# A change to a kernel

A Trainium2 kernel in raw Bass for eight cores. Each change is traced through the code before it is run; then its result is given, and at the end why.

## The inputs

From the reference program:

~~~python
kernel_name = 'mk_xattn_ffn_d2_seqx_r8_8f30dc'
~~~

The reference program's inputs, by name, type and shape, before any split over the cores:

~~~text
x: float32 [8, 128, 512]
ctx_4096: float32 [8, 128, 512]
mask_Bx1x4096_ff1: float32 [8, 1, 512]
mask_1x1xSxS2_ff0: float32 [1, 1, 128, 128]
L0_xattn_Wq: float32 [64, 128]
L0_xattn_bq: float32 [64]
L0_xattn_Wk: float32 [64, 128]
L0_xattn_bk: float32 [64]
L0_xattn_Wv: float32 [64, 128]
L0_xattn_bv: float32 [64]
L0_xattn_Wo: float32 [128, 64]
L0_xattn_bo: float32 [128]
L0_ffn_w_gate: float32 [1376, 512]
L0_ffn_w_up: float32 [1376, 512]
L0_ffn_w_down: float32 [512, 1376]
L1_xattn_Wq: float32 [4096, 512]
L1_xattn_Wk: float32 [1024, 512]
L1_xattn_Wv: float32 [1024, 512]
L1_xattn_Wo: float32 [512, 4096]
L1_xattn_q_norm_w: float32 [128]
L1_xattn_k_norm_w: float32 [128]
L1_ffn_w12: float32 [1024, 512]
L1_ffn_b12: float32 [1024]
L1_ffn_w3: float32 [512, 512]
L1_ffn_b3: float32 [512]
~~~

## The kernel

This version passes the check below. Parts that the changes do not touch are left out, as marked.

~~~python
from contextlib import ExitStack
import concourse.bass as bass
from concourse import mybir
F32 = mybir.dt.float32
FR = mybir.dt.float32r
ACT = mybir.ActivationFunctionType
ALU = mybir.AluOpType
AX_X = mybir.AxisListType.X
CORES = 8
P = 128
D = 512
KC = D // P
EPS = 1e-5
H0, DH0 = 8, 8
E0 = H0 * DH0
STACK = 32
NPATCH = D // P
MASKED = -1e30
KVH, GROUP, HD = 8, 4, 128
INTER = 1376
NBLK = -(-INTER // D)
LASTW = INTER - (NBLK - 1) * D
STREAM = (["k0", "k1", "v0", "g0", "u0", "g1", "u1", "d0", "g2", "u2", "d1", "d2", "v1", "q0", "q1"]
          + [n for g in range(2, KVH) for n in ([f"q{g}"] + [f"o{g - 3}"] * (g > 2))]
          + [f"o{g}" for g in range(KVH - 3, KVH)] + ["G", "U", "D"])
AT = {name: i for i, name in enumerate(STREAM)}
WHOLE = ("k0", "k1", "v0", "v1")
WIDTH = {"g2": LASTW, "u2": LASTW}
PARTS = {"d2": -(-LASTW // P)}
STAGES, SPLITS = 10, 4
UNSPLIT = WHOLE + ("g0", "u0", "q0", "G", "U", "D")
SPLIT = [n for n in STREAM if n not in UNSPLIT]
SPLIT_AT = {name: i for i, name in enumerate(SPLIT)}
SPLIT_PARTS = {name: 2 if name[0] == "o" else PARTS.get(name, KC) for name in SPLIT}
UNITS = [(name, a, min(a + 2, SPLIT_PARTS[name])) for name in SPLIT for a in range(0, SPLIT_PARTS[name], 2)]
def done_count(name, part=None):
    return max(i + 1 for i, (n, a, b) in enumerate(UNITS) if n == name and (part is None or a <= part < b))
def used(name):
    return AT[name] + 1
def turned_parts(n):
    return n + 1 + (n >= NBLK - 1)
DOWN = ["d0", "d1", "d2"]
GATE = ["g0", "g1", "g2"]
UP = ["u0", "u1", "u2"]
HALF = D // 2
BIAS_STEPS = (3, 4, 5)
STEPS = KVH + 3
AHEAD = (1, 1, 1, 2, 2, 2, 2, 1, 1, 0, 0)
def units_ahead(s):
    at = SPLIT_AT["q3"] + sum(AHEAD[:s])
    return sum(name in SPLIT[at:at + AHEAD[s]] for name, _, _ in UNITS)
def share(n, i, of):
    return n * (i + 1) // of - n * i // of
FILL = 16
def wait(eng, sem, value):
    if value > 0:
        eng.wait_ge(sem, value)
def build(nc, A, out):
    with ExitStack() as ctx:
        def alloc(stack):
            return lambda name, shape, dt=F32: stack.enter_context(nc.sbuf_tensor(name, shape, dt))
        ps = ctx.enter_context(nc.psum_tensor("ps", [P, 8, 512], F32))
        g_ = alloc(ctx)
        with nc.sbuf_tensor("stage", [P, STAGES, KC, D], F32) as stage:
# ... lines 65 to 68 left out
        xn = g_("xn", [P, D])
# ... lines 70 to 72 left out
        ctxT = g_("ctxT", [P, KC, P])
# ... lines 74 to 90 left out
        with ExitStack() as l0:
            a_ = alloc(l0)
            ctx_nat = a_("ctx_nat", [P, D])
            wst = a_("wst", [P, 4, P])
            stack_col = a_("stack_col", [P, 6])
            q_sel = a_("q_sel", [P, 1])
            q_bias = a_("q_bias", [P, 2])
            wv0 = a_("wv0", [P, E0])
            bv0 = a_("bv0", [P, E0])
            sel_f32 = a_("sel_f32", [2, STACK * 4])
            sel_rows = a_("sel_rows", [2, STACK * 4], FR)
            mask_row = a_("mask_row", [1, D])
            mask_step = a_("mask_step", [1, D])
            key_ones = a_("key_ones", [2, D])
            key_rows = a_("key_rows", [2, D], FR)
            q_stack = a_("q_stack", [P, 2, D])
            k_stack = a_("k_stack", [P, 2, D])
            v_aug = a_("v_aug", [P, NPATCH, H0, STACK])
            neg_pad = a_("neg_pad", [P, 2, 4, P])
            pT0 = a_("pT0", [P, 4, 2, 4, P])
            o_raw = a_("o_raw", [P, 2, 4, P])
            rden0 = a_("rden0", [P, 2, 4 * GROUP])
            o_tile = a_("o_tile", [P, NPATCH, E0])
            gel = a_("gel", [P, 2, P])
            gel_masked = a_("gel_masked", [P, 2, P])
            wo0 = a_("wo0", [P, 2, P])
            bo_row = a_("bo_row", [1, P])
            mask_g = a_("mask_g", [P, 2, P])
            zeros = a_("zeros", [P, D], mybir.dt.bfloat16)
        with ExitStack() as l1:
            a_ = alloc(l1)
# ... lines 122 to 144 left out
        names = """x_in wst_in early_in ctxT_in ctx_in value_in late_in att_in out_written
            ident_zero ident_ready const_ready zeros_ready
            chunk_used
            stats_ready mean_ready var_ready ln_rstd xn_ready ln_turned hT_ready hT_hi_ready hT_lo_ready hi_ready lo_ready q_eps_ready
            sel_zero sel_built sel_ready ones_built key_ready wst_ready q_sel_ready q_bias_ready mask_step_ready
            mask_ready factor_ready k_stack_done q_stack_done k_stack_ready q_stack_ready q_max_ready
            v0_done v0_ready vaug_zero vaug_ready neg_zero s0_done max0_ready max_turned st0_done exp0_ready pv0_done
            o_raw_ready o_raw_turned rden0_ready o0_ready oT0_done gelu_ready gel_ready wo0_done half0_ready x_ready
            k_copied v_copied ksq_ready ksum_ready kvar_ready krstd_ready knorm_ready kT_done kT_copied
            half_done silu_ready gated_ready g_turned gT_ready gT_hi_ready gT_lo_ready
            sq_ready qsum_ready qvar_ready rq_ready qnorm_ready q_turned qT_ready
            s_done masked_ready negmax_ready exp_ready rden_ready pn_ready p_turned pT_ready
            pv_done oT_ready oT_hi_ready oT_lo_ready
            bias_hi_ready bias_lo_ready""".split()
        S = {n: ctx.enter_context(nc.semaphore(n)) for n in names}
        w_in = [ctx.enter_context(nc.semaphore(f"w_in{i}")) for i in range(STAGES)]
        K0_BANK, Q0_BANK, V0_BANK = 4, 6, 3
        S_BANKS = 0, 2, 4, 2
        MAX_BANKS = 0, 2
        ST_BANKS = 0, 4, 2, 0
        PV0_BANKS, TURN0_BANKS = (4, 2), (5, 3)
        KV_BANKS = 6, 7, 6, 6
        LN_BANKS = 4, 5
        GT_BANK, DOWN_BANK = 6, 7
        KT_BANKS = 4, 5
        G1T_BANKS = 6, 4
        QT_BANK, S_BANK, PT_BANK, OT_BANK, WO_BANK = 2, 3, 4, 5, 6
        def pair_cols(q):
            return slice(2 * P * q, 2 * P * (q + 1))
        def tiles(bank):
            return ps[:, bank:bank + 2, :].rearrange("p a (s n) -> p a s n", n=P)
        def heads(bank, n=GROUP):
            return ps[:, bank].rearrange("p (h d) -> p h d", h=n)
        def slot_of(name):
            return AT[name] % STAGES
        def chunk_in(eng, name):
            eng.wait_ge(w_in[slot_of(name)], 16 * (AT[name] // STAGES + 1))
        block = ctx.enter_context(nc.Block())
        @block.sync
        def _(sp):
            sp.dma_start(x[:], A["x"]).then_inc(S["x_in"], 16)
            sp.dma_start(wst[:], A["wst"]).then_inc(S["wst_in"], 16)
            sp.dma_start(ctx_nat[:], A["ctx"]).then_inc(S["ctx_in"], 16)
            sp.dma_start(wv0[:], A["wv0"]).then_inc(S["ctx_in"], 16)
            sp.dma_start(bv0[:], A["bv0"].partition_broadcast(P)).then_inc(S["value_in"], 16)
            sp.dma_start(norm_w[:, 0:2], A["norm_w"]).then_inc(S["late_in"], 16)
            sp.dma_start(bo_row[:], A["bo0"].rearrange("d o -> o d")).then_inc(S["late_in"], 16)
            sp.dma_start(ctxT[:], A["ctxT"]).then_inc(S["ctxT_in"], 16)
            def chunk_load(c):
                name = STREAM[c]
                if c >= STAGES:
                    sp.wait_ge(S["chunk_used"], c - STAGES + 1)
                n, w = PARTS.get(name, KC), WIDTH.get(name, D)
                sp.dma_start(stage[:, slot_of(name), 0:n, :w], A["weights"][c, :, 0:n, :w])\
                  .then_inc(w_in[slot_of(name)], 16)
            for c in range(STAGES):
                chunk_load(c)
            for c in range(STAGES, len(STREAM)):
                if STREAM[c] == "q0":
                    sp.wait_ge(S["half0_ready"], 2)
                    sp.dma_start(mask1[:], A["mask1"]).then_inc(S["att_in"], 16)
                    sp.dma_start(bias_in[:], A["bias"]).then_inc(S["att_in"], 16)
                chunk_load(c)
            sp.wait_ge(S["x_ready"], 3)
            sp.dma_start(out, x[:]).then_inc(S["out_written"], 16)
            sp.wait_ge(S["out_written"], 16)
        @block.gpsimd
        def _(pool):
            V = nc.gpsimd
            V.memset(neghalf[:], -0.5).then_inc(S["const_ready"], 1)
            V.memset(zeros[:], 0.0).then_inc(S["zeros_ready"], 1)
            V.memset(key_ones[:], 1.0).then_inc(S["ones_built"], 1)
            V.memset(sel_f32[:], 0.0).then_inc(S["sel_zero"], 1)
            V.memset(ident[:], 0.0).then_inc(S["ident_zero"], 1)
            V.memset(ones[:], 1.0).then_inc(S["const_ready"], 1)
            V.memset(v_aug[:], 0.0).then_inc(S["vaug_zero"], 1)
            pool.wait_ge(S["sel_zero"], 1)
            V.affine_select(out=sel_f32[:].rearrange("p (h c) -> p h c", c=STACK),
                            in_=sel_f32[:].rearrange("p (h c) -> p h c", c=STACK),
                            compare_op=ALU.not_equal, fill=1.0, base=-3 * DH0,
                            pattern=[[0, 4], [1, STACK]], channel_multiplier=-1).then_inc(S["sel_built"], 1)
            pool.wait_ge(S["ident_zero"], 1)
            V.affine_select(out=ident[:], in_=ident[:], compare_op=ALU.not_equal, fill=1.0, base=0,
                            pattern=[[-1, P]], channel_multiplier=1).then_inc(S["ident_ready"], 1)
            def ln_power(i):
                pool.wait_ge(S["var_ready"], i + 1)
                V.tensor_tensor(rstd[:], vareps[:], neghalf[:, 0:1], ALU.pow).then_inc(S["ln_rstd"], 1)
            pool.wait_ge(S["const_ready"], 2)
            pool.wait_ge(S["wst_in"], 16)
            V.memset(wst[:].rearrange("p m (h c) -> p m h c", c=STACK)[:, 1::2, :, DH0:3 * DH0], 0.0)\
             .then_inc(S["wst_ready"], 1)
            ln_power(0)
            V.memset(neg_pad[:], 0.0).then_inc(S["neg_zero"], 1)
            pool.wait_ge(S["vaug_zero"], 1)
            V.memset(v_aug[:, :, :, DH0:DH0 + 1], 1.0).then_inc(S["vaug_ready"], 1)
            ln_power(1)
            pool.wait_ge(S["k_copied"], 2)
            V.tensor_tensor(k_norm[:], k_raw[:], k_raw[:], ALU.mult).then_inc(S["ksq_ready"], 1)
            pool.wait_ge(S["kvar_ready"], 1)
            V.tensor_tensor(krstd[:], kvar[:], neghalf[:], ALU.pow).then_inc(S["krstd_ready"], 1)
            pool.wait_ge(S["krstd_ready"], 1)
            V.tensor_tensor(k_norm[:], k_raw[:], krstd[:].unsqueeze(2).broadcast_to([P, KVH, HD]), ALU.mult)\
             .then_inc(S["knorm_ready"], 1)
            for s in range(STEPS):
                if s < KVH:
                    pool.wait_ge(S["qvar_ready"], s + 1)
                    V.tensor_tensor(rq[:], qvar[:], neghalf[:, 0:GROUP], ALU.pow).then_inc(S["rq_ready"], 1)
                if 1 <= s <= KVH:
                    g = s - 1
                    pool.wait_ge(S["rden_ready"], g + 1)
                    V.tensor_tensor(prob[:, g % 2], prob[:, g % 2],
                                    rden[:, g % 2].unsqueeze(2).broadcast_to([P, GROUP, P]), ALU.mult)\
                     .then_inc(S["pn_ready"], 1)
                if s in BIAS_STEPS:
                    i = BIAS_STEPS.index(s)
                    cols = slice(i * D, (i + 1) * D)
                    pool.wait_ge(S["bias_hi_ready"], i + 1)
                    V.tensor_tensor(bias_lo[:, cols], bias_in[:, cols], bias_hi[:, cols].bitcast(F32), ALU.subtract)\
                     .then_inc(S["bias_lo_ready"], 1)
            ln_power(3)
        @block.scalar
        def _(act):
            def copy(o, i):
                return nc.scalar.activation(o, i, ACT.Copy)
            high_units = iter(UNITS)
            def hi(n):
                for _ in range(n):
# ... lines 272 to 275 left out
                    s, w = SPLIT_AT[name] % SPLITS, WIDTH.get(name, D)
                    copy(w_hi[:, s, a:b, :w], stage[:, slot_of(name), a:b, :w]).then_inc(S["hi_ready"], 1)
            act.dma_start(mask_row[:], A["mask"]).then_inc(S["early_in"], 16)
            act.dma_start(stack_col[:], A["stack_col"]).then_inc(S["early_in"], 16)
            mask_pairs = A["mask"].rearrange("o (q a n) -> o a q n", q=2, a=2)
            act.dma_start(mask_g[0:E0], mask_pairs[0, 0].partition_broadcast(E0)).then_inc(S["late_in"], 16)
            act.dma_start(mask_g[E0:P], mask_pairs[0, 1].partition_broadcast(E0)).then_inc(S["late_in"], 16)
            act.dma_start(wo0[:], A["wo0"]).then_inc(S["late_in"], 16)
            act.wait_ge(S["sel_built"], 1)
            copy(sel_rows[:], sel_f32[:]).then_inc(S["sel_ready"], 1)
            act.wait_ge(S["ones_built"], 1)
            copy(key_rows[:], key_ones[:]).then_inc(S["key_ready"], 1)
            def q_evac(q):
                act.wait_ge(S["q_stack_done"], q + 1)
                for g in range(2):
                    nc.scalar.activation(q_stack[:, g, pair_cols(q)], ps[:, Q0_BANK + q, g * 2 * P:(g + 1) * 2 * P],
                                         ACT.Identity, bias=q_bias[:, g:g + 1]).then_inc(S["q_stack_ready"], 1)
            def kv_copy(i):
                act.wait_ge(S["chunk_used"], used(WHOLE[i]))
                dst = (k_raw, v)[i // 2][:, 4 * (i % 2):4 * (i % 2) + 4]
                copy(dst, heads(KV_BANKS[i])).then_inc(S[("k_copied", "v_copied")[i // 2]], 1)
            def exp0(u):
                act.wait_ge(S["st0_done"], u + 1)
                nc.scalar.activation(pT0[:, u], tiles(ST_BANKS[u]), ACT.Exp, scale=float(DH0) ** -0.5)\
                  .then_inc(S["exp0_ready"], 1)
            def gelu0(q):
                act.wait_ge(S["oT0_done"], q + 1)
                nc.scalar.activation(gel[:, q], ps[:, PV0_BANKS[q], 0:P], ACT.Gelu).then_inc(S["gelu_ready"], 1)
            act.wait_ge(S["q_bias_ready"], 1)
            q_evac(0)
            q_evac(1)
            for u in range(4):
                exp0(u)
            gelu0(0)
            gelu0(1)
            kv_copy(0)
            kv_copy(1)
            def ln_evac(i):
                for half in range(2):
                    act.wait_ge(S["ln_turned"], 2 * i - 1 + half)
                    copy(hT[:, 2 * half:2 * half + 2], heads(LN_BANKS[half])[:, 0:2]).then_inc(S["hT_ready"], 1)
                if i < 3:
                    act.wait_ge(S["hT_ready"], 2 * i)
                    copy(hT_hi[:], hT[:]).then_inc(S["hT_hi_ready"], 1)
# ... lines 320 to 396 left out
        def _(dve):
            V = nc.vector
# ... lines 399 to 406 left out
            def ln_low(i):
                dve.wait_ge(S["hT_hi_ready"], i)
                V.tensor_tensor(hT_lo[:], hT[:], hT_hi[:].bitcast(F32), ALU.subtract).then_inc(S["hT_lo_ready"], 1)
# ... lines 410 to 419 left out
            def stats_of(half=None):
                n = HALF
                src = x[:] if half is None else x[:, half * n:(half + 1) * n]
                V.bn_stats(stats[:, half or 0], src).then_inc(S["stats_ready"], 1)
            def mean_of(i, parts=1):
                dve.wait_ge(S["stats_ready"], i + 1 + (i >= 1))
                V.bn_aggr(meanvar[:], stats[:, 0:parts]).then_inc(S["mean_ready"], 1)
                dve.wait_ge(S["mean_ready"], i + 1)
            def variance(i):
                V.tensor_scalar(vareps[:], meanvar[:, 1:2], EPS, None, ALU.add).then_inc(S["var_ready"], 1)
            def normalize(i, parts=1):
                dve.wait_ge(S["ln_rstd"], 1 if i == 0 else 3)
                n = D // parts
                for h in range(parts):
                    V.tensor_scalar(xn[:, h * n:(h + 1) * n], x[:, h * n:(h + 1) * n], meanvar[:, 0:1], rstd[:],
                                    ALU.subtract, ALU.mult).then_inc(S["xn_ready"], 1)
            def center(i, parts=1):
                mean_of(i, parts)
                for half in range(2):
                    cols = slice(half * HALF, (half + 1) * HALF)
                    V.tensor_scalar(xn[:, cols], x[:, cols], meanvar[:, 0:1], None, ALU.subtract).then_inc(S["xn_ready"], 1)
                variance(i)
                if i == 2:
                    dve.wait_ge(S["var_ready"], i + 1)
                    V.tensor_scalar(q_eps[:], vareps[:], EPS, None, ALU.mult).then_inc(S["q_eps_ready"], 1)
            dve.wait_ge(S["early_in"], 32)
            V.tensor_scalar(mask_step[:], mask_row[:], 0.0, -MASKED, ALU.is_gt, ALU.mult).then_inc(S["mask_step_ready"], 1)
            V.scalar_tensor_tensor(q_sel[:], stack_col[:, 4:5], 1.0, stack_col[:, 5:6], ALU.add, ALU.add)\
             .then_inc(S["q_sel_ready"], 1)
            dve.wait_ge(S["mask_step_ready"], 1)
            dve.wait_ge(S["key_ready"], 1)
            V.tensor_scalar(key_rows[0:1, :], mask_step[:], MASKED, None, ALU.add).then_inc(S["mask_ready"], 1)
            dve.wait_ge(S["x_in"], 16)
            stats_of()
            mean_of(0)
            variance(0)
            dve.wait_ge(S["q_sel_ready"], 1)
            V.tensor_scalar(q_bias[:], stack_col[:, 1:4:2], q_sel[:], None, ALU.mult).then_inc(S["q_bias_ready"], 1)
            normalize(0, 2)
            def k_evac(q):
                dve.wait_ge(S["k_stack_done"], q + 1)
                V.tensor_tensor(k_stack[:, :, pair_cols(q)], ps[:, K0_BANK + q].rearrange("p (g n) -> p g n", g=2),
                                stack_col[:, 0:4:2].unsqueeze(2).broadcast_to([P, 2, 2 * P]), ALU.add)\
                 .then_inc(S["k_stack_ready"], 1)
            def max0(u):
                q, half = divmod(u, 2)
                dve.wait_ge(S["s0_done"], u + 1)
                V.tensor_reduce(neg_pad[:, q].rearrange("p s (h c) -> p h s c", c=STACK)
                                [:, 2 * half:2 * half + 2, :, 3 * DH0 + 1],
                                tiles(S_BANKS[u]), AX_X, ALU.max, negate=True).then_inc(S["max0_ready"], 1)
            def q_max(q):
                dve.wait_ge(S["max_turned"], q + 1)
                stack = q_stack[:, :, pair_cols(q)].rearrange("p g (s n) -> p s g n", n=P)
                V.tensor_tensor(stack, ps[:, MAX_BANKS[q]].rearrange("p (s g n) -> p s g n", s=2, g=2), stack, ALU.add)\
                 .then_inc(S["q_max_ready"], 1)
            def o_evac(q):
                dve.wait_ge(S["pv0_done"], q + 1)
                V.tensor_copy(o_raw[:, q], heads(PV0_BANKS[q])).then_inc(S["o_raw_ready"], 1)
            def out0(q):
                dve.wait_ge(S["o_raw_turned"], q + 1)
                o = ps[:, TURN0_BANKS[q]].rearrange("p (h c) -> p h c", c=STACK)
                V.reciprocal(rden0[:, q].unsqueeze(2), o[:, :, DH0:DH0 + 1]).then_inc(S["rden0_ready"], 1)
                dve.wait_ge(S["rden0_ready"], q + 1)
                V.tensor_tensor(o_tile[:, 2 * q:2 * q + 2].rearrange("p s (h e) -> p (s h) e", e=DH0), o[:, :, 0:DH0],
                                rden0[:, q].unsqueeze(2).broadcast_to([P, 4 * GROUP, DH0]), ALU.mult)\
                 .then_inc(S["o0_ready"], 1)
            def mask_gel(q):
                dve.wait_ge(S["gelu_ready"], q + 1)
                V.tensor_tensor(gel_masked[:, q], gel[:, q], mask_g[:, q], ALU.mult).then_inc(S["gel_ready"], 1)
            def add0(q):
                dve.wait_ge(S["wo0_done"], q + 1)
                V.tensor_tensor(x[:, pair_cols(q)], ps[:, TURN0_BANKS[q], 0:2 * P], x[:, pair_cols(q)], ALU.add)\
                 .then_inc(S["half0_ready"], 1)
                dve.wait_ge(S["half0_ready"], q + 1)
                stats_of(q)
            dve.wait_ge(S["vaug_ready"], 1)
            dve.wait_ge(S["value_in"], 16)
            dve.wait_ge(S["v0_done"], 1)
            V.tensor_tensor(v_aug[:, :, :, 0:DH0],
                            ps[:, V0_BANK, 0:NPATCH * E0].rearrange("p (s h e) -> p s h e", s=NPATCH, h=H0),
                            bv0[:].rearrange("p (h e) -> p h e", e=DH0).unsqueeze(1).broadcast_to([P, NPATCH, H0, DH0]),
                            ALU.add).then_inc(S["v0_ready"], 1)
            k_evac(0)
            k_evac(1)
            dve.wait_ge(S["neg_zero"], 1)
            max0(0)
            max0(1)
            dve.wait_ge(S["q_stack_ready"], 4)
            q_max(0)
            max0(2)
            max0(3)
            q_max(1)
            dve.wait_ge(S["late_in"], 16 * 5)
            V.tensor_scalar(norm_w[:, 2:3], norm_w[:, 0:1], norm_w[:, 1:2], float(HD) ** -0.5,
                            ALU.mult, ALU.mult).then_inc(S["factor_ready"], 1)
            o_evac(0)
            out0(0)
            o_evac(1)
            mask_gel(0)
            out0(1)
            add0(0)
            mask_gel(1)
            add0(1)
            def gate_up(n, bank, w=D):
                dve.wait_ge(S["silu_ready"], n + 1)
                dve.wait_ge(S["chunk_used"], used(UP[n]))
                wait(dve, S["g_turned"], n - 1)
                V.scalar_tensor_tensor(gated[:, n % 2, :w], ps[:, bank, :w], rstd[:], silu[:, n % 2, :w],
                                       ALU.mult, ALU.mult)\
                 .then_inc(S["gated_ready"], 1)
            def add_to_x(bank, last):
                dve.wait_ge(S["chunk_used"], used(last))
                V.tensor_tensor(x[:], x[:], ps[:, bank], ALU.add).then_inc(S["x_ready"], 1)
# ... lines 533 to 612 left out
        def _(pe):
            T = nc.tensor
# ... lines 615 to 630 left out
                return last
            def kv(name, p):
                i = WHOLE.index(name)
                if p == 0:
                    chunk_in(pe, name)
                    if i == 0:
                        pe.wait_ge(S["ctxT_in"], 16)
                        pe.wait_ge(S["q_stack_ready"], 2)
                    elif i == 1:
                        pe.wait_ge(S["q_stack_ready"], 4)
                    else:
                        pe.wait_ge(S[("k_copied", "v_copied")[i - 2]], 1)
                last = T.matmul(ps[:, KV_BANKS[i]], ctxT[:, p], stage[:, slot_of(name), p], start=p == 0, stop=p == KC - 1)
                if p == KC - 1:
                    last.then_inc(S["chunk_used"], 1)
            def turn(bank, src, n=KC, w=P):
                for k in range(n):
                    last = T.transpose(heads(bank)[:, k], src(k), ident[:])
                return last
            pe.wait_ge(S["ident_ready"], 1)
            pe.wait_ge(S["zeros_ready"], 1)
            def fill(bank, n):
                for _ in range(n):
                    T.matmul(ps[:, bank], zeros[:, 0:P], zeros[:], start=True, stop=True)
            fill(0, FILL)
            pe.wait_ge(S["ctx_in"], 32)
            for s in range(NPATCH):
                last = T.matmul(ps[:, V0_BANK, s * E0:(s + 1) * E0], ctx_nat[:, s * P:(s + 1) * P], wv0[:],
                                start=True, stop=True)
            last.then_inc(S["v0_done"], 1)
            def group(g):
                return slice(g * 2 * P, (g + 1) * 2 * P)
            def k_stacks(q):
                pe.wait_ge(S["xn_ready"], q + 1)
                for g in range(2):
                    T.matmul(ps[:, K0_BANK + q, group(g)], wst[:, 2 * g], xn[:, pair_cols(q)], start=g == 0, stop=False)
                pe.wait_ge(S["sel_ready"], 1)
                pe.wait_ge(S["mask_ready"], 1)
                for g in range(2):
                    last = T.matmul(ps[:, K0_BANK + q, group(g)], sel_rows[:], key_rows[:, pair_cols(q)],
                                    start=False, stop=g == 1)
                last.then_inc(S["k_stack_done"], 1)
            def q_stacks(q):
                pe.wait_ge(S["wst_ready"], 1)
                for g in range(2):
                    last = T.matmul(ps[:, Q0_BANK + q, group(g)], wst[:, 2 * g + 1], xn[:, pair_cols(q)],
                                    start=g == 0, stop=g == 1)
                last.then_inc(S["q_stack_done"], 1)
            def score_tiles(bank, u, turned):
                q, half = divmod(u, 2)
                for s in range(4):
                    patch, grp = 2 * q + s // 2, s % 2
                    for a in range(2):
                        h = 2 * half + a
                        rows = slice(STACK * h, STACK * h + STACK)
                        cols = slice(patch * P, patch * P + P)
                        qs, ks = q_stack[rows, grp, cols], k_stack[rows, grp, cols]
                        last = T.matmul(tiles(bank)[:, a, s], ks if turned else qs, qs if turned else ks,
                                        start=True, stop=True)
                return last
            def scores(u):
                q = u // 2
                pe.wait_ge(S["k_stack_ready"], (1, 1, 2, 2)[u])
                pe.wait_ge(S["q_stack_ready"], 2 * q + 2)
                if u == 1:
                    pe.wait_ge(S["v0_ready"], 1)
                if u == 3:
                    pe.wait_ge(S["max0_ready"], 2)
                score_tiles(S_BANKS[u], u, False).then_inc(S["s0_done"], 1)
            def turn_max(q):
                pe.wait_ge(S["max0_ready"], 2 * q + 2)
                for s in range(4):
                    last = T.transpose(heads(MAX_BANKS[q])[:, s], neg_pad[:, q, s], ident[:])
                last.then_inc(S["max_turned"], 1)
            def scores_turned(u):
                pe.wait_ge(S["q_max_ready"], u // 2 + 1)
                if u == 1:
                    pe.wait_ge(S["max0_ready"], 3)
                if u == 3:
                    pe.wait_ge(S["exp0_ready"], 1)
                score_tiles(ST_BANKS[u], u, True).then_inc(S["st0_done"], 1)
            def times_v0(q):
                pe.wait_ge(S["exp0_ready"], 2 * q + 2)
                for s in range(4):
                    for h in range(4):
                        half, a = divmod(h, 2)
                        last = T.matmul(heads(PV0_BANKS[q])[STACK * h:STACK * h + STACK, s],
                                        v_aug[:, 2 * q + s // 2, 4 * (s % 2) + h], pT0[:, 2 * q + half, a, s],
                                        start=True, stop=True)
                last.then_inc(S["pv0_done"], 1)
            def turn_raw(q):
                pe.wait_ge(S["o_raw_ready"], q + 1)
                turn(TURN0_BANKS[q], lambda s: o_raw[:, q, s]).then_inc(S["o_raw_turned"], 1)
            def turn_o0(q):
                pe.wait_ge(S["o0_ready"], q + 1)
                T.transpose(ps[:, PV0_BANKS[q], 0:P], o_tile[:, 2 * q:2 * q + 2].rearrange("p a e -> p (a e)"), ident[:])\
                 .then_inc(S["oT0_done"], 1)
            def bias_patches(q):
                pe.wait_ge(S["late_in"], 16 * 5)
                T.matmul(ps[:, TURN0_BANKS[q], 0:2 * P], bo_row[:], mask_row[:, pair_cols(q)], start=True, stop=False)
            def out_patches(q):
                pe.wait_ge(S["gel_ready"], q + 1)
                for a in range(2):
                    last = T.matmul(ps[:, TURN0_BANKS[q], a * P:(a + 1) * P], wo0[:, a], gel_masked[:, q],
                                    start=False, stop=a == 1)
                last.then_inc(S["wo0_done"], 1)
            k_stacks(0)
            q_stacks(0)
            k_stacks(1)
            scores(0)
            q_stacks(1)
            scores(1)
            fill(6, 4)
            scores(2)
            turn_max(0)
            scores(3)
            fill(7, 3)
            scores_turned(0)
            fill(7, 2)
            scores_turned(1)
            kv("k0", 0)
            turn_max(1)
            kv("k0", 1)
            times_v0(0)
            kv("k0", 2)
            scores_turned(2)
            scores_turned(3)
            turn_raw(0)
            kv("k0", 3)
            turn_o0(0)
            bias_patches(0)
            times_v0(1)
            kv("k1", 0)
            turn_raw(1)
            out_patches(0)
            kv("k1", 1)
            turn_o0(1)
            bias_patches(1)
            kv("k1", 2)
            out_patches(1)
            kv("k1", 3)
            for p in range(2):
                kv("v0", p)
            def ln_turn(i):
                for half in range(2):
                    pe.wait_ge(S["xn_ready"], 2 * i + 1 + half if i < 3 else 7)
                    turn(LN_BANKS[half], lambda k: xn[:, (2 * half + k) * P:(2 * half + k + 1) * P], 2)\
                        .then_inc(S["ln_turned"], 1)
            def ln_wait(i, k):
                pe.wait_ge(S["hT_ready"], 2 * i - 1 + k // 2)
# ... lines 781 to 788 left out
            def project(name, bank, parts=range(KC), start=True):
                w = WIDTH.get(name, D)
                for k in parts:
                    part(name, k, ps[:, bank, :w], token_rows(name, k), start and k == 0, k == KC - 1)
# ... lines 793 to 895 left out
            def half_down(j):
                pe.wait_ge(S["gT_ready"], j + 1)
                for k in range(2 * j, 2 * j + 2):
                    part("D", k, ps[:, DOWN_BANK], (gT[:, k],), False, k == KC - 1)
# ... lines 900 to 907 left out
def kernel(**inputs):
# ... lines 909 to 919 left out
    wst = np.zeros((P, 4, P), np.float32)
    stack_col = np.zeros((P, 6), np.float32)
# ... lines 922 to 932 left out
    wo0 = np.zeros((P, 2, P), np.float32)
    for n in range(2):
        wo0[E0 * n:E0 * n + E0, n] = a["L0_xattn_Wo"].T
    weights = np.zeros((len(STREAM), P, KC, D), np.float32)
    def put(name, w, row, col):
        block = w.T[row:row + D, col:col + D]
        for k in range(-(-block.shape[0] // P)):
            b = block[k * P:(k + 1) * P]
            weights[AT[name], :b.shape[0], k, :b.shape[1]] = b
# ... lines 942 to 970 left out
        ctx = a["ctx_4096"][b]
# ... lines 972 to 979 left out
    A = {n[3:]: nc.dram_tensor(n, v.shape, mybir.dt.from_np(v.dtype), kind="ExternalInput").ap()
         for n, v in feeds[0].items()}
    out = nc.dram_tensor("out_0", (P, D), F32, kind="ExternalOutput").ap()
# ... lines 983 to 986 left out
~~~

## The check

Each version is built for the chip and then run in the instruction-level simulator with its race detector on. The run must end, and the outputs must be finite and agree with the reference within bounds. A version can fail by a data race, a semaphore race, a deadlock, NaN or inf, wrong values, a read of memory that it has not written, or a refusal by the build. The simulator fills memory that was never written with NaN and refuses most reads of bytes that still belong to an earlier tile. The race detector takes semaphore waits and drains, with what follows from them, as order. Queue order serves between TensorE's matmuls and transposes, except in the row-tile case below; on another engine it does not order a compute instruction's write after an earlier compute instruction's read, whatever the distance. It also counts as data races, when nothing orders them, two engines on one PSUM bank and 32-partition quadrant, reads included; two matmuls from different row tiles of one tiling mode into one bank and quadrant; and two Pool instructions in which different Q7 cores both read or both write the same 16 partitions, the cores being counted from each operand's start partition. A wait on an engine's compute instruction covers its earlier compute instructions. Most reads of SBUF or PSUM bytes last written under another tensor's name are refused, padding included.

## Change 1, to the kernel above

~~~diff
--- before.py
+++ after.py
@@ -51,7 +51,7 @@
     return sum(name in SPLIT[at:at + AHEAD[s]] for name, _, _ in UNITS)
 def share(n, i, of):
     return n * (i + 1) // of - n * i // of
-FILL = 16
+FILL = 13
 def wait(eng, sem, value):
     if value > 0:
         eng.wait_ge(sem, value)
@@ -93,8 +93,8 @@
             ctx_nat = a_("ctx_nat", [P, D])
             wst = a_("wst", [P, 4, P])
             stack_col = a_("stack_col", [P, 6])
-            q_sel = a_("q_sel", [P, 1])
-            q_bias = a_("q_bias", [P, 2])
+            lo_bias = a_("lo_bias", [P, 2, 2])
+            neg_hi = a_("neg_hi", [P, 2, 2, 2, 2 * P], FR)
             wv0 = a_("wv0", [P, E0])
             bv0 = a_("bv0", [P, E0])
             sel_f32 = a_("sel_f32", [2, STACK * 4])
@@ -103,8 +103,8 @@
             mask_step = a_("mask_step", [1, D])
             key_ones = a_("key_ones", [2, D])
             key_rows = a_("key_rows", [2, D], FR)
-            q_stack = a_("q_stack", [P, 2, D])
-            k_stack = a_("k_stack", [P, 2, D])
+            q_stack = a_("q_stack", [P, 2, D], FR)
+            k_stack = a_("k_stack", [P, 2, D], FR)
             v_aug = a_("v_aug", [P, NPATCH, H0, STACK])
             neg_pad = a_("neg_pad", [P, 2, 4, P])
             pT0 = a_("pT0", [P, 4, 2, 4, P])
@@ -112,10 +112,10 @@
             rden0 = a_("rden0", [P, 2, 4 * GROUP])
             o_tile = a_("o_tile", [P, NPATCH, E0])
             gel = a_("gel", [P, 2, P])
-            gel_masked = a_("gel_masked", [P, 2, P])
+            out_masked = a_("out_masked", [P, 2, 2 * P])
             wo0 = a_("wo0", [P, 2, P])
-            bo_row = a_("bo_row", [1, P])
-            mask_g = a_("mask_g", [P, 2, P])
+            bo_col = a_("bo_col", [P, 1])
+            mask_b = a_("mask_b", [P, D])
             zeros = a_("zeros", [P, D], mybir.dt.bfloat16)
         with ExitStack() as l1:
             a_ = alloc(l1)
@@ -146,10 +146,10 @@
             ident_zero ident_ready const_ready zeros_ready
             chunk_used
             stats_ready mean_ready var_ready ln_rstd xn_ready ln_turned hT_ready hT_hi_ready hT_lo_ready hi_ready lo_ready q_eps_ready
-            sel_zero sel_built sel_ready ones_built key_ready wst_ready q_sel_ready q_bias_ready mask_step_ready
-            mask_ready factor_ready k_stack_done q_stack_done k_stack_ready q_stack_ready q_max_ready
+            sel_zero sel_built sel_ready ones_built key_ready lo_bias_ready mask_step_ready
+            mask_ready factor_ready neg_hi_ready k_stack_done q_stack_done k_stack_ready q_stack_ready q_max_ready
             v0_done v0_ready vaug_zero vaug_ready neg_zero s0_done max0_ready max_turned st0_done exp0_ready pv0_done
-            o_raw_ready o_raw_turned rden0_ready o0_ready oT0_done gelu_ready gel_ready wo0_done half0_ready x_ready
+            o_raw_ready o_raw_turned rden0_ready o0_ready oT0_done gelu_ready wo0_done out_masked_ready half0_ready x_ready
             k_copied v_copied ksq_ready ksum_ready kvar_ready krstd_ready knorm_ready kT_done kT_copied
             half_done silu_ready gated_ready g_turned gT_ready gT_hi_ready gT_lo_ready
             sq_ready qsum_ready qvar_ready rq_ready qnorm_ready q_turned qT_ready
@@ -157,13 +157,14 @@
             pv_done oT_ready oT_hi_ready oT_lo_ready
             bias_hi_ready bias_lo_ready""".split()
         S = {n: ctx.enter_context(nc.semaphore(n)) for n in names}
+        k0_in = [ctx.enter_context(nc.semaphore(f"k0_in{p}")) for p in range(KC)]
         w_in = [ctx.enter_context(nc.semaphore(f"w_in{i}")) for i in range(STAGES)]
         K0_BANK, Q0_BANK, V0_BANK = 4, 6, 3
         S_BANKS = 0, 2, 4, 2
         MAX_BANKS = 0, 2
         ST_BANKS = 0, 4, 2, 0
         PV0_BANKS, TURN0_BANKS = (4, 2), (5, 3)
-        KV_BANKS = 6, 7, 6, 6
+        KV_BANKS = 7, 6, 7, 6
         LN_BANKS = 4, 5
         GT_BANK, DOWN_BANK = 6, 7
         KT_BANKS = 4, 5
@@ -178,7 +179,7 @@
         def slot_of(name):
             return AT[name] % STAGES
         def chunk_in(eng, name):
-            eng.wait_ge(w_in[slot_of(name)], 16 * (AT[name] // STAGES + 1))
+            eng.wait_ge(w_in[slot_of(name)], 16 * (AT[name] // STAGES + (slot_of(name) > 0)))
         block = ctx.enter_context(nc.Block())
         @block.sync
         def _(sp):
@@ -186,10 +187,14 @@
             sp.dma_start(wst[:], A["wst"]).then_inc(S["wst_in"], 16)
             sp.dma_start(ctx_nat[:], A["ctx"]).then_inc(S["ctx_in"], 16)
             sp.dma_start(wv0[:], A["wv0"]).then_inc(S["ctx_in"], 16)
+            sp.dma_start(ctxT[:], A["ctxT"]).then_inc(S["ctxT_in"], 16)
+            for p in range(KC):
+                sp.dma_start(stage[:, 0, p], A["weights"][0, :, p]).then_inc(k0_in[p], 16)
             sp.dma_start(bv0[:], A["bv0"].partition_broadcast(P)).then_inc(S["value_in"], 16)
+            sp.dma_start(mask_b[:], A["mask"].partition_broadcast(P)).then_inc(S["late_in"], 16)
+            sp.dma_start(wo0[:], A["wo0"]).then_inc(S["late_in"], 16)
+            sp.dma_start(bo_col[:], A["bo0"]).then_inc(S["late_in"], 16)
             sp.dma_start(norm_w[:, 0:2], A["norm_w"]).then_inc(S["late_in"], 16)
-            sp.dma_start(bo_row[:], A["bo0"].rearrange("d o -> o d")).then_inc(S["late_in"], 16)
-            sp.dma_start(ctxT[:], A["ctxT"]).then_inc(S["ctxT_in"], 16)
             def chunk_load(c):
                 name = STREAM[c]
                 if c >= STAGES:
@@ -197,7 +202,7 @@
                 n, w = PARTS.get(name, KC), WIDTH.get(name, D)
                 sp.dma_start(stage[:, slot_of(name), 0:n, :w], A["weights"][c, :, 0:n, :w])\
                   .then_inc(w_in[slot_of(name)], 16)
-            for c in range(STAGES):
+            for c in range(1, STAGES):
                 chunk_load(c)
             for c in range(STAGES, len(STREAM)):
                 if STREAM[c] == "q0":
@@ -211,13 +216,14 @@
         @block.gpsimd
         def _(pool):
             V = nc.gpsimd
+            V.memset(zeros[:], 0.0).then_inc(S["zeros_ready"], 1)
             V.memset(neghalf[:], -0.5).then_inc(S["const_ready"], 1)
-            V.memset(zeros[:], 0.0).then_inc(S["zeros_ready"], 1)
             V.memset(key_ones[:], 1.0).then_inc(S["ones_built"], 1)
             V.memset(sel_f32[:], 0.0).then_inc(S["sel_zero"], 1)
             V.memset(ident[:], 0.0).then_inc(S["ident_zero"], 1)
             V.memset(ones[:], 1.0).then_inc(S["const_ready"], 1)
             V.memset(v_aug[:], 0.0).then_inc(S["vaug_zero"], 1)
+            V.memset(neg_pad[:], 0.0).then_inc(S["neg_zero"], 1)
             pool.wait_ge(S["sel_zero"], 1)
             V.affine_select(out=sel_f32[:].rearrange("p (h c) -> p h c", c=STACK),
                             in_=sel_f32[:].rearrange("p (h c) -> p h c", c=STACK),
@@ -230,13 +236,9 @@
                 pool.wait_ge(S["var_ready"], i + 1)
                 V.tensor_tensor(rstd[:], vareps[:], neghalf[:, 0:1], ALU.pow).then_inc(S["ln_rstd"], 1)
             pool.wait_ge(S["const_ready"], 2)
-            pool.wait_ge(S["wst_in"], 16)
-            V.memset(wst[:].rearrange("p m (h c) -> p m h c", c=STACK)[:, 1::2, :, DH0:3 * DH0], 0.0)\
-             .then_inc(S["wst_ready"], 1)
-            ln_power(0)
-            V.memset(neg_pad[:], 0.0).then_inc(S["neg_zero"], 1)
             pool.wait_ge(S["vaug_zero"], 1)
             V.memset(v_aug[:, :, :, DH0:DH0 + 1], 1.0).then_inc(S["vaug_ready"], 1)
+            ln_power(0)
             ln_power(1)
             pool.wait_ge(S["k_copied"], 2)
             V.tensor_tensor(k_norm[:], k_raw[:], k_raw[:], ALU.mult).then_inc(S["ksq_ready"], 1)
@@ -277,19 +279,17 @@
                     copy(w_hi[:, s, a:b, :w], stage[:, slot_of(name), a:b, :w]).then_inc(S["hi_ready"], 1)
             act.dma_start(mask_row[:], A["mask"]).then_inc(S["early_in"], 16)
             act.dma_start(stack_col[:], A["stack_col"]).then_inc(S["early_in"], 16)
-            mask_pairs = A["mask"].rearrange("o (q a n) -> o a q n", q=2, a=2)
-            act.dma_start(mask_g[0:E0], mask_pairs[0, 0].partition_broadcast(E0)).then_inc(S["late_in"], 16)
-            act.dma_start(mask_g[E0:P], mask_pairs[0, 1].partition_broadcast(E0)).then_inc(S["late_in"], 16)
-            act.dma_start(wo0[:], A["wo0"]).then_inc(S["late_in"], 16)
             act.wait_ge(S["sel_built"], 1)
             copy(sel_rows[:], sel_f32[:]).then_inc(S["sel_ready"], 1)
             act.wait_ge(S["ones_built"], 1)
             copy(key_rows[:], key_ones[:]).then_inc(S["key_ready"], 1)
-            def q_evac(q):
-                act.wait_ge(S["q_stack_done"], q + 1)
+            def stack_high(q, m):
+                bank, sel = ((K0_BANK, 5), (Q0_BANK, 4))[m]
+                act.wait_ge(S[("k_stack_done", "q_stack_done")[m]], q + 1)
                 for g in range(2):
-                    nc.scalar.activation(q_stack[:, g, pair_cols(q)], ps[:, Q0_BANK + q, g * 2 * P:(g + 1) * 2 * P],
-                                         ACT.Identity, bias=q_bias[:, g:g + 1]).then_inc(S["q_stack_ready"], 1)
+                    nc.scalar.activation(neg_hi[:, q, m, g], ps[:, bank + q * (m == 0), g * 2 * P:(g + 1) * 2 * P],
+                                         ACT.Identity, bias=lo_bias[:, m, g:g + 1], scale=stack_col[:, sel:sel + 1])\
+                      .then_inc(S["neg_hi_ready"], 1)
             def kv_copy(i):
                 act.wait_ge(S["chunk_used"], used(WHOLE[i]))
                 dst = (k_raw, v)[i // 2][:, 4 * (i % 2):4 * (i % 2) + 4]
@@ -301,14 +301,15 @@
             def gelu0(q):
                 act.wait_ge(S["oT0_done"], q + 1)
                 nc.scalar.activation(gel[:, q], ps[:, PV0_BANKS[q], 0:P], ACT.Gelu).then_inc(S["gelu_ready"], 1)
-            act.wait_ge(S["q_bias_ready"], 1)
-            q_evac(0)
-            q_evac(1)
+            act.wait_ge(S["lo_bias_ready"], 2)
+            for q in range(2):
+                stack_high(q, 0)
+                stack_high(q, 1)
             for u in range(4):
                 exp0(u)
+            kv_copy(0)
             gelu0(0)
             gelu0(1)
-            kv_copy(0)
             kv_copy(1)
             def ln_evac(i):
                 for half in range(2):
@@ -442,25 +443,26 @@
                 if i == 2:
                     dve.wait_ge(S["var_ready"], i + 1)
                     V.tensor_scalar(q_eps[:], vareps[:], EPS, None, ALU.mult).then_inc(S["q_eps_ready"], 1)
-            dve.wait_ge(S["early_in"], 32)
-            V.tensor_scalar(mask_step[:], mask_row[:], 0.0, -MASKED, ALU.is_gt, ALU.mult).then_inc(S["mask_step_ready"], 1)
-            V.scalar_tensor_tensor(q_sel[:], stack_col[:, 4:5], 1.0, stack_col[:, 5:6], ALU.add, ALU.add)\
-             .then_inc(S["q_sel_ready"], 1)
-            dve.wait_ge(S["mask_step_ready"], 1)
-            dve.wait_ge(S["key_ready"], 1)
-            V.tensor_scalar(key_rows[0:1, :], mask_step[:], MASKED, None, ALU.add).then_inc(S["mask_ready"], 1)
             dve.wait_ge(S["x_in"], 16)
             stats_of()
             mean_of(0)
             variance(0)
-            dve.wait_ge(S["q_sel_ready"], 1)
-            V.tensor_scalar(q_bias[:], stack_col[:, 1:4:2], q_sel[:], None, ALU.mult).then_inc(S["q_bias_ready"], 1)
+            dve.wait_ge(S["early_in"], 32)
+            V.tensor_scalar(mask_step[:], mask_row[:], 0.0, -MASKED, ALU.is_gt, ALU.mult).then_inc(S["mask_step_ready"], 1)
+            for m, sel in ((0, 5), (1, 4)):
+                V.tensor_scalar(lo_bias[:, m], stack_col[:, m:4:2], stack_col[:, sel:sel + 1], None, ALU.mult)\
+                 .then_inc(S["lo_bias_ready"], 1)
             normalize(0, 2)
-            def k_evac(q):
-                dve.wait_ge(S["k_stack_done"], q + 1)
-                V.tensor_tensor(k_stack[:, :, pair_cols(q)], ps[:, K0_BANK + q].rearrange("p (g n) -> p g n", g=2),
-                                stack_col[:, 0:4:2].unsqueeze(2).broadcast_to([P, 2, 2 * P]), ALU.add)\
-                 .then_inc(S["k_stack_ready"], 1)
+            dve.wait_ge(S["mask_step_ready"], 1)
+            dve.wait_ge(S["key_ready"], 1)
+            V.tensor_scalar(key_rows[0:1, :], mask_step[:], MASKED, None, ALU.add).then_inc(S["mask_ready"], 1)
+            def stack_rest(q, m):
+                bank, dst = ((K0_BANK + q, k_stack), (Q0_BANK, q_stack))[m]
+                for g in range(2):
+                    dve.wait_ge(S["neg_hi_ready"], 4 * q + 2 * m + g + 1)
+                    V.scalar_tensor_tensor(dst[:, g, pair_cols(q)], ps[:, bank, g * 2 * P:(g + 1) * 2 * P],
+                                           stack_col[:, 2 * g + m:2 * g + m + 1], neg_hi[:, q, m, g].bitcast(F32),
+                                           ALU.add, ALU.add).then_inc(S[("k_stack_ready", "q_stack_ready")[m]], 1)
             def max0(u):
                 q, half = divmod(u, 2)
                 dve.wait_ge(S["s0_done"], u + 1)
@@ -470,7 +472,8 @@
             def q_max(q):
                 dve.wait_ge(S["max_turned"], q + 1)
                 stack = q_stack[:, :, pair_cols(q)].rearrange("p g (s n) -> p s g n", n=P)
-                V.tensor_tensor(stack, ps[:, MAX_BANKS[q]].rearrange("p (s g n) -> p s g n", s=2, g=2), stack, ALU.add)\
+                V.tensor_tensor(stack, ps[:, MAX_BANKS[q]].rearrange("p (s g n) -> p s g n", s=2, g=2),
+                                stack.bitcast(F32), ALU.add)\
                  .then_inc(S["q_max_ready"], 1)
             def o_evac(q):
                 dve.wait_ge(S["pv0_done"], q + 1)
@@ -483,15 +486,17 @@
                 V.tensor_tensor(o_tile[:, 2 * q:2 * q + 2].rearrange("p s (h e) -> p (s h) e", e=DH0), o[:, :, 0:DH0],
                                 rden0[:, q].unsqueeze(2).broadcast_to([P, 4 * GROUP, DH0]), ALU.mult)\
                  .then_inc(S["o0_ready"], 1)
-            def mask_gel(q):
-                dve.wait_ge(S["gelu_ready"], q + 1)
-                V.tensor_tensor(gel_masked[:, q], gel[:, q], mask_g[:, q], ALU.mult).then_inc(S["gel_ready"], 1)
             def add0(q):
                 dve.wait_ge(S["wo0_done"], q + 1)
-                V.tensor_tensor(x[:, pair_cols(q)], ps[:, TURN0_BANKS[q], 0:2 * P], x[:, pair_cols(q)], ALU.add)\
+                V.scalar_tensor_tensor(out_masked[:, q], ps[:, TURN0_BANKS[q], 0:2 * P], bo_col[:], mask_b[:, pair_cols(q)],
+                                       ALU.add, ALU.mult).then_inc(S["out_masked_ready"], 1)
+                dve.wait_ge(S["out_masked_ready"], q + 1)
+                V.tensor_tensor(x[:, pair_cols(q)], out_masked[:, q], x[:, pair_cols(q)], ALU.add)\
                  .then_inc(S["half0_ready"], 1)
                 dve.wait_ge(S["half0_ready"], q + 1)
                 stats_of(q)
+            stack_rest(0, 0)
+            stack_rest(0, 1)
             dve.wait_ge(S["vaug_ready"], 1)
             dve.wait_ge(S["value_in"], 16)
             dve.wait_ge(S["v0_done"], 1)
@@ -499,26 +504,23 @@
                             ps[:, V0_BANK, 0:NPATCH * E0].rearrange("p (s h e) -> p s h e", s=NPATCH, h=H0),
                             bv0[:].rearrange("p (h e) -> p h e", e=DH0).unsqueeze(1).broadcast_to([P, NPATCH, H0, DH0]),
                             ALU.add).then_inc(S["v0_ready"], 1)
-            k_evac(0)
-            k_evac(1)
             dve.wait_ge(S["neg_zero"], 1)
             max0(0)
+            stack_rest(1, 0)
             max0(1)
-            dve.wait_ge(S["q_stack_ready"], 4)
+            stack_rest(1, 1)
             q_max(0)
             max0(2)
             max0(3)
             q_max(1)
-            dve.wait_ge(S["late_in"], 16 * 5)
+            dve.wait_ge(S["late_in"], 16 * 4)
             V.tensor_scalar(norm_w[:, 2:3], norm_w[:, 0:1], norm_w[:, 1:2], float(HD) ** -0.5,
                             ALU.mult, ALU.mult).then_inc(S["factor_ready"], 1)
             o_evac(0)
             out0(0)
             o_evac(1)
-            mask_gel(0)
             out0(1)
             add0(0)
-            mask_gel(1)
             add0(1)
             def gate_up(n, bank, w=D):
                 dve.wait_ge(S["silu_ready"], n + 1)
@@ -631,12 +633,12 @@
                 return last
             def kv(name, p):
                 i = WHOLE.index(name)
-                if p == 0:
+                if i == 0:
+                    pe.wait_ge(S["ctxT_in"], 16)
+                    pe.wait_ge(k0_in[p], 16)
+                elif p == 0:
                     chunk_in(pe, name)
-                    if i == 0:
-                        pe.wait_ge(S["ctxT_in"], 16)
-                        pe.wait_ge(S["q_stack_ready"], 2)
-                    elif i == 1:
+                    if i == 1:
                         pe.wait_ge(S["q_stack_ready"], 4)
                     else:
                         pe.wait_ge(S[("k_copied", "v_copied")[i - 2]], 1)
@@ -647,20 +649,21 @@
                 for k in range(n):
                     last = T.transpose(heads(bank)[:, k], src(k), ident[:])
                 return last
-            pe.wait_ge(S["ident_ready"], 1)
             pe.wait_ge(S["zeros_ready"], 1)
             def fill(bank, n):
                 for _ in range(n):
                     T.matmul(ps[:, bank], zeros[:, 0:P], zeros[:], start=True, stop=True)
             fill(0, FILL)
-            pe.wait_ge(S["ctx_in"], 32)
-            for s in range(NPATCH):
-                last = T.matmul(ps[:, V0_BANK, s * E0:(s + 1) * E0], ctx_nat[:, s * P:(s + 1) * P], wv0[:],
-                                start=True, stop=True)
-            last.then_inc(S["v0_done"], 1)
+            def values():
+                pe.wait_ge(S["ctx_in"], 32)
+                for n in range(NPATCH):
+                    last = T.matmul(ps[:, V0_BANK, n * E0:(n + 1) * E0], ctx_nat[:, n * P:(n + 1) * P], wv0[:],
+                                    start=True, stop=True)
+                last.then_inc(S["v0_done"], 1)
             def group(g):
                 return slice(g * 2 * P, (g + 1) * 2 * P)
             def k_stacks(q):
+                pe.wait_ge(S["wst_in"], 16)
                 pe.wait_ge(S["xn_ready"], q + 1)
                 for g in range(2):
                     T.matmul(ps[:, K0_BANK + q, group(g)], wst[:, 2 * g], xn[:, pair_cols(q)], start=g == 0, stop=False)
@@ -671,9 +674,9 @@
                                     start=False, stop=g == 1)
                 last.then_inc(S["k_stack_done"], 1)
             def q_stacks(q):
-                pe.wait_ge(S["wst_ready"], 1)
+                wait(pe, S["q_stack_ready"], 2 * q)
                 for g in range(2):
-                    last = T.matmul(ps[:, Q0_BANK + q, group(g)], wst[:, 2 * g + 1], xn[:, pair_cols(q)],
+                    last = T.matmul(ps[:, Q0_BANK, group(g)], wst[:, 2 * g + 1], xn[:, pair_cols(q)],
                                     start=g == 0, stop=g == 1)
                 last.then_inc(S["q_stack_done"], 1)
             def score_tiles(bank, u, turned):
@@ -690,7 +693,7 @@
                 return last
             def scores(u):
                 q = u // 2
-                pe.wait_ge(S["k_stack_ready"], (1, 1, 2, 2)[u])
+                pe.wait_ge(S["k_stack_ready"], 2 * q + 2)
                 pe.wait_ge(S["q_stack_ready"], 2 * q + 2)
                 if u == 1:
                     pe.wait_ge(S["v0_ready"], 1)
@@ -698,6 +701,7 @@
                     pe.wait_ge(S["max0_ready"], 2)
                 score_tiles(S_BANKS[u], u, False).then_inc(S["s0_done"], 1)
             def turn_max(q):
+                pe.wait_ge(S["ident_ready"], 1)
                 pe.wait_ge(S["max0_ready"], 2 * q + 2)
                 for s in range(4):
                     last = T.transpose(heads(MAX_BANKS[q])[:, s], neg_pad[:, q, s], ident[:])
@@ -725,52 +729,46 @@
                 pe.wait_ge(S["o0_ready"], q + 1)
                 T.transpose(ps[:, PV0_BANKS[q], 0:P], o_tile[:, 2 * q:2 * q + 2].rearrange("p a e -> p (a e)"), ident[:])\
                  .then_inc(S["oT0_done"], 1)
-            def bias_patches(q):
-                pe.wait_ge(S["late_in"], 16 * 5)
-                T.matmul(ps[:, TURN0_BANKS[q], 0:2 * P], bo_row[:], mask_row[:, pair_cols(q)], start=True, stop=False)
             def out_patches(q):
-                pe.wait_ge(S["gel_ready"], q + 1)
+                pe.wait_ge(S["late_in"], 16 * 4)
+                pe.wait_ge(S["gelu_ready"], q + 1)
                 for a in range(2):
-                    last = T.matmul(ps[:, TURN0_BANKS[q], a * P:(a + 1) * P], wo0[:, a], gel_masked[:, q],
-                                    start=False, stop=a == 1)
+                    last = T.matmul(ps[:, TURN0_BANKS[q], a * P:(a + 1) * P], wo0[:, a], gel[:, q],
+                                    start=True, stop=True)
                 last.then_inc(S["wo0_done"], 1)
             k_stacks(0)
             q_stacks(0)
+            values()
             k_stacks(1)
             scores(0)
             q_stacks(1)
             scores(1)
-            fill(6, 4)
+            kv("k0", 0)
+            kv("k0", 1)
+            turn_max(0)
             scores(2)
-            turn_max(0)
             scores(3)
-            fill(7, 3)
             scores_turned(0)
-            fill(7, 2)
             scores_turned(1)
-            kv("k0", 0)
+            kv("k0", 2)
             turn_max(1)
-            kv("k0", 1)
+            kv("k0", 3)
             times_v0(0)
-            kv("k0", 2)
             scores_turned(2)
             scores_turned(3)
+            kv("k1", 0)
             turn_raw(0)
-            kv("k0", 3)
+            kv("k1", 1)
             turn_o0(0)
-            bias_patches(0)
             times_v0(1)
-            kv("k1", 0)
+            kv("k1", 2)
             turn_raw(1)
             out_patches(0)
-            kv("k1", 1)
+            kv("k1", 3)
             turn_o0(1)
-            bias_patches(1)
-            kv("k1", 2)
+            kv("v0", 0)
             out_patches(1)
-            kv("k1", 3)
-            for p in range(2):
-                kv("v0", p)
+            kv("v0", 1)
             def ln_turn(i):
                 for half in range(2):
                     pe.wait_ge(S["xn_ready"], 2 * i + 1 + half if i < 3 else 7)
~~~

### Trace

1. The hunks, in order.
 - `FILL` goes 16 to 13.
 - `q_sel` and `q_bias` become `lo_bias` [P,2,2] and `neg_hi` [P,2,2,2,256] FR.
 - `q_stack` and `k_stack` become FR.
 - `gel_masked`, `bo_row`, `mask_g` become `out_masked`, `bo_col`, `mask_b`.
 - Semaphores: `lo_bias_ready`, `neg_hi_ready`, `out_masked_ready` and four `k0_in` come in; `wst_ready`, `q_sel_ready`, `q_bias_ready`, `gel_ready` go.
 - `KV_BANKS` is 7, 6, 7, 6.
 - `chunk_in` counts slot 0 one load lower.
 - SP loads k0 in four parts, plus `mask_b`, `wo0`, `bo_col`, and skips chunk 0 in its loop.
 - Pool moves memsets and drops the `wst` one.
 - ACT `q_evac` becomes `stack_high`; `kv_copy(0)` moves ahead of the gelus.
 - DVE gets `stack_rest` and a masking `add0`.
 - PE: `values()`, a single Q0 bank, changed waits and order, no bias matmul.
 - Host code is untouched.

2. Slot 0 counts. Chunk 0 no longer increments `w_in[0]`. Chunk 10 (`d1`) is the first to do so, and `chunk_in` asks 16*(1+0)=16. Slot 1: `k1` asks 16*(0+1)=16, chunk 11 asks 32. `kv("k0", p)` waits `k0_in[p]` at 16, one DMA each. Refilling slot 0 still waits `chunk_used` 1. The counts close.

3. `late_in`. Four DMAs remain: `mask_b`, `wo0`, `bo_col`, `norm_w`, total 64. Both printed waits are `16 * 4`. Closed for the printed code.

4. Stack arithmetic. `stack_high` writes scale*psum + `lo_bias`, where `lo_bias[:, m] = stack_col[:, m:4:2] * stack_col[:, sel]`, with `sel` 5 for K and 4 for Q. ACT uses the same pairing. `stack_rest` uses bias column `2*g+m`: K 0,2 and Q 1,3, matching the slices `m:4:2`. The old `q_sel` was 1+col4+col5 and zeroed the rows that the Pool memset also zeroed, which fits selectors of -1 on low rows. The host `stack_col` lines are left out in part, so this is only consistent, not proven.

5. Startup, for deadlock. PE `k_stacks(0)` needs `wst_in`, `xn_ready` 1, `sel_ready`, `mask_ready`. DVE reaches `mask_ready` after `normalize`, which needs `ln_rstd` 1; Pool gives that after `var_ready` 1, which DVE issues earlier. ACT needs `lo_bias_ready` 2, issued before `normalize`. `q_stacks(0)` waits for nothing more. `scores(0)` needs K 2 and Q 2, produced by `stack_rest(0,0)` and `(0,1)` from `neg_hi_ready` 1 to 4. `q_stacks(1)` waits Q 2 and then feeds `stack_high(1,1)`. DVE `max0(0)`, `stack_rest(1,0)`, `max0(1)`, `stack_rest(1,1)`, `q_max(0)` need s0 1, neg_hi 6, s0 2, neg_hi 8, turned 1; PE issues in that order. No cycle.

6. Can ACT and DVE be in one PSUM bank together during the new evacuation? ACT, for q=0, m=0:
 `nc.scalar.activation(neg_hi[:, q, m, g], ps[:, bank + q * (m == 0), g * 2 * P:(g + 1) * 2 * P], ...)`
 For g=0 it reads bank 4 columns 0..255 and raises `neg_hi_ready` to 1. For g=1 it reads bank 4 columns 256..511 and raises it to 2. Nothing stands between the two.
 DVE, same q and m: `dve.wait_ge(S["neg_hi_ready"], 4 * q + 2 * m + g + 1)`. At g=0 this is 1, after which `V.scalar_tensor_tensor` reads `ps[:, 4, 0:256]`. That wait orders DVE's first read behind ACT's first activation only. ACT's second activation waits for `k_stack_done` 1 alone, not for DVE. Both operands span 128 partitions, hence all four quadrants of bank 4.
 Could something else order the pair? `k_stack_ready` is raised by DVE, but ACT waits on it nowhere in this stretch. DVE's earlier waits (`key_ready`, `x_in`, `early_in`) come before any activation of the loop. The pair is unordered. The Trainium skill's PSUM page says any two different engines on one bank and quadrant collide, ScalarE-read with VectorE-read included, disjoint columns too; the check counts reads as well.

7. The other trips. m=1, q=0: bank 6, DVE g=0 waits 3 while ACT's g=1 raises 4; same hazard. q=1, m=0: bank 5, waits 5 and 6. DVE sits behind `max0(0)` there, whose `s0_done` chain proves only `neg_hi_ready` 4, so ACT's sixth activation is not ordered either. Last, m=1, q=1: bank 6, waits 7 and 8; DVE is behind `max0(1)`, which proves nothing about 8. All four meet it, and the wait closes only the g=1 reads.

8. Does `q_max` read `q_stack`, now written by DVE itself, without a wait? `q_max(0)` waits `max_turned` 1, raised by PE after `scores(0)` waited Q 2. `q_max(1)` follows `scores(2)`, which waited Q 4. Ordered by semaphores.

9. KV banks. k0 in bank 7 has no earlier writer in the printed order, as the fills of 7 are gone. k1 in bank 6 waits Q 4, after DVE's and hence ACT's last bank 6 reads. v0 in bank 7 waits `k_copied` 1. Later users of banks 6 and 7 (`turn_gated`, `half_turn`, `down`, among others) are left out and not judged.

10. Bank 5 and 3 reuse. `out_patches(q)` waits `gelu_ready`, behind `oT0_done`, behind `o0_ready`, so `out0` has finished its reads. The two `start=True` matmuls write disjoint columns and accumulate nothing. `add0` waits `out_masked_ready` before its second op. Score banks keep their waits: `turn_max` on max0 2 and 4, `scores(3)` on max0 2, `scores_turned(1)` on max0 3.

11. Operands. Scale and bias as [P,1] pointers are allowed on ScalarE, and each DVE op has one PSUM tensor. `A["mask"].partition_broadcast(P)` into [P,D] depends on the host shape and the builder, so it leaves some doubt. Space cannot be totalled.

12. Forecast: the leading fault is step 6, ACT's g=1 activation against DVE's g=0 read of bank 4, unordered from the first trip on. No certain earlier fault appeared. The expected failure is a data race in the form of a PSUM bank conflict.

Verdict before the run: it fails with a data race (chance of passing: 5 in 100).

### Result

The version failed with a data race.

~~~text
PsumBankConflict: PSUM bank conflict (core 0): DVE READ(ps) and the earlier Activation READ(ps) both use PSUM bank 4, partitions 0-31, and nothing orders them: the earlier instruction is Activation instruction #6 and engine DVE is only synchronized with Activation instructions through #5.
Prior Instruction I-207 : ACT Activation out=[dt.float32r@neg_hi_set+256:[[2048, 128], [1, 256]]] in=[dt.float32@ps_set+2304:[[4096, 128], [1, 256]], dt.float32@lo_bias_set+1:[[4, 128], [1, 1]], dt.float32@stack_col_set+5:[[6, 128], [1, 1]], 0] func=ActivationFunctionType.Identity  update:S[neg_hi_ready]++1
Current Instruction I-524 : DVE TensorScalarPtr wait:S[neg_hi_ready]>=1 out=[dt.float32r@k_stack_set:[[1024, 128], [1, 256]]] in=[dt.float32@ps_set+2048:[[4096, 128], [1, 256]], dt.float32@stack_col_set:[[6, 128], [1, 1]], dt.float32@neg_hi_set:[[2048, 128], [1, 256]]] op0=AluOpType.add reverse0=False op1=AluOpType.add reverse1=False apply_transpose=False is_tensor_scalar_addr=False is_scalar_tensor_tensor=True is_tensor_tensor_scan=False negate_second_output=False  update:S[k_stack_ready]++1
~~~

## Trying a fix

Step 6 found this: DVE I-524 waits `neg_hi_ready` 1 and reads bank 4 while Activation #6, I-207, the g=1 read, is unordered. Step 7 names the other three trips. `stack_rest` needs the pair's count, `4 * q + 2 * m + 2`, before its first read, which mends all four.

~~~diff
--- before.py
+++ after.py
@@ -459,6 +459,6 @@
             def stack_rest(q, m):
                 bank, dst = ((K0_BANK + q, k_stack), (Q0_BANK, q_stack))[m]
+                dve.wait_ge(S["neg_hi_ready"], 4 * q + 2 * m + 2)
                 for g in range(2):
-                    dve.wait_ge(S["neg_hi_ready"], 4 * q + 2 * m + g + 1)
                     V.scalar_tensor_tensor(dst[:, g, pair_cols(q)], ps[:, bank, g * 2 * P:(g + 1) * 2 * P],
                                            stack_col[:, 2 * g + m:2 * g + m + 1], neg_hi[:, q, m, g].bitcast(F32),
~~~

The waits become 2, 4, 6 and 8, each reached by ACT without waiting on the DVE reads it now precedes, so no deadlock arises. ACT then moves to another bank; its return to bank 6 follows `q_stack_ready` 2 through PE. No space changes. The remaining risk is a fault hidden so far, chiefly in left-out users of banks 6 and 7 after the `KV_BANKS` swap, or in accuracy. Chance of passing: 83 in 100.

The patched version passed the check.

The pass confirms that one wait per pair orders both ScalarE reads before DVE's first, and that no second fault met the check, in the left-out users of banks 6 and 7 or in accuracy; the patched version was not run on a chip. The patch cures the fault. It gives up only the overlap of ScalarE's g=1 read with DVE's g=0 read, which was the conflict itself. No other printed place needs mending.

## Why change 1 failed

The deciding rule is in the check's description and in the Trainium skill's PSUM page: two engines on one bank and 32-partition quadrant conflict, read against read and disjoint columns included. Before the change each of these banks was evacuated by one engine, the K banks by DVE in `k_evac` and the Q banks by ScalarE in `q_evac`. On a chip such an overlap would be harmful: the page reports the collision error and mostly wrong data for colliding readers.

The trace in hindsight. The forecast was right: step 6 decided it, and the message shows the pair that it named. Step 7's counts recompute, but the run stopped at the first pair, so the other three were not shown in the failing version. One detail of step 5 is wrong: PE does not issue in the order listed there, since `k_stacks(1)`, which leads to `neg_hi_ready` 6, comes before `scores(0)`, and `q_stacks(1)`, which leads to 8, before `scores(1)`. Its conclusion stands, because each producer is still issued before DVE needs it. Steps 4 and 11 left host contents, the `mask_b` broadcast and the space total open; the patched version, which keeps those lines, settles them for the check, and step 9's left-out users of banks 6 and 7 as well.

To carry over. When two engines evacuate one PSUM bank, check that every access by one is ordered, in either direction, against every access by the other to the same bank and 32-partition quadrant, reads and disjoint columns included. A wait per column piece orders that piece's two reads, but leaves the first engine's next piece free to meet the second engine's current one. Where the first engine runs on without waiting, as here, the second engine's first read has to wait for the first engine's last.
